# Handing the packed Q/K/V PSUM bank from the Scalar engine to the Vector engine in the attention front end of a DiT block kernel

A Trainium2 kernel in raw Bass, reviewed for correctness before it was run.

## The reference

~~~python
import numpy as np
import jax
import jax.numpy as jnp
def _softmax(x, axis=-1):
    return jax.nn.softmax(x, axis=axis)
def _gelu(x):
    return jax.nn.gelu(x, approximate=True)
def _silu(x):
    return jax.nn.silu(x)
def _sigmoid(x):
    return jax.nn.sigmoid(x)
def _layernorm(x, axis=-1, eps=1e-05):
    m = jnp.mean(x, axis=axis, keepdims=True)
    v = jnp.var(x, axis=axis, keepdims=True)
    return (x - m) / jnp.sqrt(v + eps)
def _scatter_add(tgt, idx, src, axis=0):
    return tgt.at[idx].add(src)
def _segment_sum(src, seg, n):
    return jax.ops.segment_sum(src, seg, n)
kernel_name = 'mk_cond_seq_d1_seqx_r8_fb9be7'
def setup_inputs(seed: int=0):
    np.random.seed(seed)
    _w = jnp.asarray
    def _rec_inputs():
        import jax
        import jax.numpy as jnp
        _rk = jax.random.key(seed)
        x = -0.0003482 + 1 * jax.random.normal(jax.random.fold_in(_rk, 1), (32, 128, 144), jnp.float32)
        _lenS = 128 - jax.random.randint(jax.random.fold_in(_rk, 7), (32,), 0, max(1, 128 // 4) + 1, jnp.int32)
        _lenS2 = 128 - jax.random.randint(jax.random.fold_in(_rk, 8), (32,), 0, max(1, 128 // 4) + 1, jnp.int32)
        cond_1152 = -0.00342701 + 1.00097 * jax.random.normal(jax.random.fold_in(_rk, 11), (32, 144), jnp.float32)
        return (x, cond_1152)
    x, cond_1152 = _rec_inputs()
    def _L0_cond_setup():
        import jax, jax.numpy as jnp
        import numpy as np
        B, T, D, H = (64, 32, 144, 16)
        HD = D // H
        EPS = 1e-06
        def _ln(x):
            mu = jnp.mean(x, axis=-1, keepdims=True)
            var = jnp.var(x, axis=-1, keepdims=True)
            return (x - mu) * jax.lax.rsqrt(var + EPS)
        def _modulate(x, shift, scale):
            return x * (1.0 + scale[:, None, :]) + shift[:, None, :]
        def _attn(x, Wq, Wk, Wv, Wp, bp):
            b, t, d = x.shape
            q = (x @ Wq).reshape(b, t, H, HD).transpose(0, 2, 1, 3)
            k = (x @ Wk).reshape(b, t, H, HD).transpose(0, 2, 1, 3)
            v = (x @ Wv).reshape(b, t, H, HD).transpose(0, 2, 1, 3)
            scores = jnp.einsum('bhqd,bhkd->bhqk', q, k) / np.sqrt(HD)
            mask = jnp.triu(jnp.ones((t, t), bool), k=1)
            scores = jnp.where(mask, -jnp.inf, scores)
            w = jax.nn.softmax(scores, axis=-1)
            ctx = jnp.einsum('bhqk,bhkd->bhqd', w, v).transpose(0, 2, 1, 3).reshape(b, t, d)
            return ctx @ Wp + bp
        def _mlp(x, W1, b1, W2, b2):
            return jax.nn.silu(x @ W1 + b1) @ W2 + b2
        key = jax.random.key(seed)
        ks = jax.random.split(key, 12)
        s = lambda fan_in: 1.0 / np.sqrt(fan_in)
        return {'x': jax.random.normal(ks[0], (B, T, D), jnp.float32), 'c': jax.random.normal(ks[1], (B, D), jnp.float32), 'Wq': jax.random.normal(ks[2], (D, D), jnp.float32) * s(D), 'Wk': jax.random.normal(ks[3], (D, D), jnp.float32) * s(D), 'Wv': jax.random.normal(ks[4], (D, D), jnp.float32) * s(D), 'Wp': jax.random.normal(ks[5], (D, D), jnp.float32) * s(D), 'bp': jnp.zeros((D,), jnp.float32), 'W1': jax.random.normal(ks[6], (D, 4 * D), jnp.float32) * s(D), 'b1': jnp.zeros((4 * D,), jnp.float32), 'W2': jax.random.normal(ks[7], (4 * D, D), jnp.float32) * s(4 * D), 'b2': jnp.zeros((D,), jnp.float32), 'Wa': jax.random.normal(ks[8], (D, 6 * D), jnp.float32) * s(D), 'ba': jnp.zeros((6 * D,), jnp.float32)}
    _L0_cond_all = _L0_cond_setup()
    _L0_cond_in = {k: v for k, v in _L0_cond_all.items() if k in ('Wq', 'Wk', 'Wv', 'Wp', 'bp', 'W1', 'b1', 'W2', 'b2', 'Wa', 'ba')}
    del _L0_cond_all
    return {'x': x, 'cond_1152': cond_1152, 'L0_cond_Wq': _L0_cond_in['Wq'], 'L0_cond_Wk': _L0_cond_in['Wk'], 'L0_cond_Wv': _L0_cond_in['Wv'], 'L0_cond_Wp': _L0_cond_in['Wp'], 'L0_cond_bp': _L0_cond_in['bp'], 'L0_cond_W1': _L0_cond_in['W1'], 'L0_cond_b1': _L0_cond_in['b1'], 'L0_cond_W2': _L0_cond_in['W2'], 'L0_cond_b2': _L0_cond_in['b2'], 'L0_cond_Wa': _L0_cond_in['Wa'], 'L0_cond_ba': _L0_cond_in['ba']}
def reference(x, cond_1152, L0_cond_Wq, L0_cond_Wk, L0_cond_Wv, L0_cond_Wp, L0_cond_bp, L0_cond_W1, L0_cond_b1, L0_cond_W2, L0_cond_b2, L0_cond_Wa, L0_cond_ba):
    import jax
    import jax.numpy as jnp
    def _L0_cond_ref(x, c, Wq, Wk, Wv, Wp, bp, W1, b1, W2, b2, Wa, ba):
        import jax, jax.numpy as jnp
        import numpy as np
        B, T, D, H = (64, 32, 144, 16)
        HD = D // H
        EPS = 1e-06
        def _ln(x):
            mu = jnp.mean(x, axis=-1, keepdims=True)
            var = jnp.var(x, axis=-1, keepdims=True)
            return (x - mu) * jax.lax.rsqrt(var + EPS)
        def _modulate(x, shift, scale):
            return x * (1.0 + scale[:, None, :]) + shift[:, None, :]
        def _attn(x, Wq, Wk, Wv, Wp, bp):
            b, t, d = x.shape
            q = (x @ Wq).reshape(b, t, H, HD).transpose(0, 2, 1, 3)
            k = (x @ Wk).reshape(b, t, H, HD).transpose(0, 2, 1, 3)
            v = (x @ Wv).reshape(b, t, H, HD).transpose(0, 2, 1, 3)
            scores = jnp.einsum('bhqd,bhkd->bhqk', q, k) / np.sqrt(HD)
            mask = jnp.triu(jnp.ones((t, t), bool), k=1)
            scores = jnp.where(mask, -jnp.inf, scores)
            w = jax.nn.softmax(scores, axis=-1)
            ctx = jnp.einsum('bhqk,bhkd->bhqd', w, v).transpose(0, 2, 1, 3).reshape(b, t, d)
            return ctx @ Wp + bp
        def _mlp(x, W1, b1, W2, b2):
            return jax.nn.silu(x @ W1 + b1) @ W2 + b2
        mod = jax.nn.silu(c) @ Wa + ba
        sh_msa, sc_msa, g_msa, sh_mlp, sc_mlp, g_mlp = jnp.split(mod, 6, axis=1)
        x = x + g_msa[:, None, :] * _attn(_modulate(_ln(x), sh_msa, sc_msa), Wq, Wk, Wv, Wp, bp)
        x = x + g_mlp[:, None, :] * _mlp(_modulate(_ln(x), sh_mlp, sc_mlp), W1, b1, W2, b2)
        return x
    x = _L0_cond_ref(x, cond_1152, L0_cond_Wq, L0_cond_Wk, L0_cond_Wv, L0_cond_Wp, L0_cond_bp, L0_cond_W1, L0_cond_b1, L0_cond_W2, L0_cond_b2, L0_cond_Wa, L0_cond_ba)
    return x
_drawn_inputs = setup_inputs
def setup_inputs(seed=0):
    import zlib
    import numpy as np
    out = dict(_drawn_inputs(seed))
    spreads = {'L0_cond_bp': (0.0, 0.1),
     'L0_cond_b1': (0.0, 0.1),
     'L0_cond_b2': (0.0, 0.1),
     'L0_cond_ba': (0.0, 0.1)}
    factors = {}
    for name, (base, spread) in spreads.items():
        noise = np.random.default_rng([zlib.crc32(name.encode()), seed]).standard_normal(out[name].shape)
        drawn = base * np.exp(spread * noise) if base else spread * noise
        out[name] = jnp.asarray(drawn.astype(out[name].dtype))
    for name, factor in factors.items():
        out[name] = (out[name] * factor).astype(out[name].dtype)
    return out
~~~

## The kernel before

This version failed with a data race:

~~~text
PsumBankConflict: PSUM bank conflict (core 0): DVE READ(bank1) and the earlier Activation READ(bank1) both use PSUM bank 1, partitions 0-31, and nothing orders them: the earlier instruction is Activation instruction #8 and engine DVE is only synchronized with Activation instructions through #7. Two engines may not access one 2048-byte PSUM bank within the same 32-partition quadrant at the same time, reads included and whether or not their bytes overlap (here partitions 0-127 on Activation and 0-127 on DVE): the bank is one single-ported RAM per partition and the hardware does not arbitrate. On trn2 the NEFF runs to completion and NRT reports TRAINIUM_NC_ERROR_TYPE_PSUM_COLLISION (NRT_EXEC_COMPLETED_WITH_ERR, code 1004), a colliding read can return corrupted data and a colliding Activation or DVE write is mostly dropped; measured for every pairing of a PE write, an Activation read or write and a DVE read or write in one block, clean across quadrants and across banks. Order the two with a semaphore wait, or put them on different banks. (neuron-cc's scheduler fences such pairs, in a pass concourse does not run; Tile serializes the accesses to each PSUM bank.)
Prior Instruction I-550 : ACT TensorCopy out=[dt.float32@vx0_set:[[160, 128], [10, 16], [1, 9]]] in=[dt.float32@bank1_set+288:[[512, 128], [1, 144]]]  update:S[v_ready]++1
[cut]
~~~

~~~python
from contextlib import ExitStack
import numpy as np
import concourse.bass as bass
from concourse import mybir
F32 = mybir.dt.float32
F32R = mybir.dt.float32r
BF16 = mybir.dt.bfloat16
ALU = mybir.AluOpType
ACT = mybir.ActivationFunctionType
AX = mybir.AxisListType
NB, T, D = 32, 128, 144
H = 16
HD = D // H
FF = 4 * D
EPS = 1e-6
SCALE = float(1.0 / np.sqrt(HD))
KA = 128
KB = D - KA
HH = H // 2
FC = (FF + 127) // 128
FL = FF - (FC - 1) * 128
MASKED = -3.0e38
Y_LO_B, Y_HI_B, Y_LO_A = D, D + KB, D + 2 * KB
YW = D + 2 * KB + KA
HS = 64
def slots(q, k):
    return q * HD, H * HS + (k - q) * HD
def build(nc, x, cond, Wq, Wk, Wv, Wp, bp, W1, b1, W2, b2, Wa, ba, out):
    mod_dram = nc.dram_tensor("modulation", [NB, 6 * D], F32, kind="Internal").ap()
    ctx = ExitStack()
    with ctx:
        def sb(name, shape, dt=F32):
            return ctx.enter_context(nc.sbuf_tensor(name, shape, dt))
        def sem(name):
            return ctx.enter_context(nc.semaphore(name))
        def view(t, offset, dims, parts=128):
            width = int(np.prod(t.shape[1:]))
            return bass.AP(t, offset, [[width, parts], *dims])
        def slot_pair(p, q, k):
            offset, step = slots(q, k)
            return view(stack[p], offset, [[step, 2], [HS, H], [1, HD]])
        identf = sb("identf", [128, 128])
        identb = sb("identb", [128, 128], BF16)
        mask = sb("mask", [128, 128], BF16)
        pick = sb("pick", [128, HH, 128], BF16)
        wqkv = sb("wqkv", [128, 3 * D])
        wqkv_tail = sb("wqkv_tail", [3 * KB, 3 * D])
        w1 = sb("w1", [128, FF])
        w1_tail = sb("w1_tail", [3 * KB, FF])
        wqkv_hi = sb("wqkv_hi", [128, 3 * D], F32R)
        wqkv_lo = sb("wqkv_lo", [128, 3 * D], F32R)
        wqkv_rest = sb("wqkv_rest", [3 * KB, 3 * D], F32R)
        w1_hi = sb("w1_hi", [128, FF], F32R)
        w1_lo = sb("w1_lo", [128, FF], F32R)
        w1_rest = sb("w1_rest", [3 * KB, FF], F32R)
        wp_a = sb("wp_a", [128, D])
        wp_b = sb("wp_b", [KB + 1, D])
        w2 = sb("w2", [128, FC, D])
        b1c = sb("b1c", [128, FC])
        wa_a = sb("wa_a", [128, 6 * D])
        wa_b = sb("wa_b", [KB + 1, 6 * D])
        cond_sb = sb("cond_sb", [NB, D])
        cond_silu = sb("cond_silu", [NB, D + 1])
        condT = sb("condT", [128, 2, NB])
        mod = sb("mod", [NB, 6 * D])
        xr = sb("xr", [128, NB, D])
        st1 = sb("st1", [128, NB, 6])
        st2 = sb("st2", [128, NB, 6])
        mv = sb("mv", [128, NB, 2])
        ve = sb("ve", [128, NB])
        sd = sb("sd", [128, NB])
        rsd = sb("rsd", [128, NB])
        rstd = sb("rstd", [128, NB])
        nmr = sb("nmr", [128, NB])
        bcm = [sb(f"bcm{p}", [128, 2 * D]) for p in range(2)]
        bcg = [sb(f"bcg{p}", [128, D]) for p in range(2)]
        tn = [sb(f"tn{p}", [128, D]) for p in range(2)]
        ts = [sb(f"ts{p}", [128, D]) for p in range(2)]
        ym = [sb(f"ym{p}", [128, D]) for p in range(2)]
        y3 = [sb(f"y3{p}", [128, YW], F32R) for p in range(2)]
        yT = [sb(f"yT{p}", [128, 3, 256], F32R) for p in range(2)]
        stack = [sb(f"stack{p}", [128, 2 * H * HS], BF16) for p in range(2)]
        resid = [sb(f"resid{p}", [128, 2 * D]) for p in range(2)]
        vx = [sb(f"vx{p}", [128, H, HD + 1]) for p in range(2)]
        qkT = [sb(f"qkT{p}", [128, 2, HH, 128], BF16) for p in range(2)]
        mx = sb("mx", [128, 2, HH])
        mm = [sb(f"mm{h}", [128, 128], BF16) for h in range(2)]
        mT = [sb(f"mT{h}", [128, 128], BF16) for h in range(2)]
        P = [sb(f"P{h}", [128, HH, 128]) for h in range(2)]
        ctxT = sb("ctxT", [128, 4, 128])
        rden = sb("rden", [128, H])
        ctxn = sb("ctxn", [128, D + 1])
        backT = sb("backT", [128, 2, 128])
        gated = sb("gated", [128, D])
        hT = [sb(f"hT{p}", [128, FC, 256]) for p in range(2)]
        gated2 = [sb(f"gated2{t}", [128, D]) for t in range(2)]
        bank = [ctx.enter_context(nc.psum_tensor(f"bank{i}", [128, 512], F32)) for i in range(8)]
        B_XT, B_QKV, B_QKT, B_CTX = 0, 1, 2, 7
        S_BANK = (3, 4)
        ST_BANK = (5, 6)
        H_BANK = (2, 3, 4, 7, 2)
        s = {n: sem(n) for n in (
            "x_in0 x_in1 x_in2 x_in3 cond_in wa_in wqkv_in w1_in wp_in w2_in b1_in "
            "mod_out bcm_in0 bcm_in1 bcg_in0 bcg_in1 out_done "
            "consts vconsts cond_act cond_T condT_ev mod_mm mod_ev weights "
            "stats aggr ve_ready sd_ready nchain norm_ready "
            "t_ready scaled ym_ready yhi_ready y_ready xT_done yT_ready qkv_done hi_ready v_ready qkv_read resid_ready "
            "mid_ready stack_ready dup_ready qT_done kT_done qTev kTev "
            "s_done max_done mhi mm_ready mT_done mT_ev st_done exp_done p_ready pv_done "
            "ctxT_ev tok_done rden_ready ctxn_ready back_done back_ev wp_done gated_ready gated_read x1_ready stats2 "
            "bc2_in0 bc2_in1 t2_ready scaled2 ym2_ready yhi2_ready y2_ready xT2_done yT2_ready w1_done silu_done w2_done "
            "gated2_ready result_ready").split()}
        def wait(eng, name, value):
            if not (isinstance(value, int) and value <= 0):
                eng.wait_ge(s[name], value)
        def later(i, p, d):
            return i + (p + d) // 2, (p + d) % 2
        def sequences(eng, step):
            step(0, 0, False, True, True)
            with eng.Fori(0, (NB - 4) // 2) as i:
                step(i, 1, True, True, True)
                step(i + 1, 0, True, True, True)
            for b in range(NB - 3, NB):
                step(b // 2, b % 2, True, b + 1 < NB, b + 2 < NB)
        XG = NB // 4
        NPAIR = NB // 2
        block = ctx.enter_context(nc.Block())
        @block.sync
        def _(sp):
            sp.dma_start(cond_sb[:, :], cond).then_inc(s["cond_in"], 16)
            xv = x.rearrange("b t d -> t b d")
            sp.dma_start(xr[:, 0:XG, :], xv[:, 0:XG, :]).then_inc(s["x_in0"], 16)
            sp.dma_start(wa_a[:, :], Wa[0:KA, :]).then_inc(s["wa_in"], 16)
            sp.dma_start(wa_b[0:KB, :], Wa[KA:D, :]).then_inc(s["wa_in"], 16)
            sp.dma_start(wa_b[KB:KB + 1, :], ba.unsqueeze(0)).then_inc(s["wa_in"], 16)
            for g in range(1, 4):
                sp.dma_start(xr[:, g * XG:(g + 1) * XG, :], xv[:, g * XG:(g + 1) * XG, :])\
                    .then_inc(s[f"x_in{g}"], 16)
            for n, w in enumerate((Wq, Wk, Wv)):
                sp.dma_start(wqkv[:, n * D:(n + 1) * D], w[0:KA, :]).then_inc(s["wqkv_in"], 16)
                for r in range(3):
                    sp.dma_start(wqkv_tail[r * KB:(r + 1) * KB, n * D:(n + 1) * D], w[KA:D, :])\
                        .then_inc(s["wqkv_in"], 16)
            sp.dma_start(wp_a[:, :], Wp[0:KA, :]).then_inc(s["wp_in"], 16)
            sp.dma_start(wp_b[0:KB, :], Wp[KA:D, :]).then_inc(s["wp_in"], 16)
            sp.dma_start(wp_b[KB:KB + 1, :], bp.unsqueeze(0)).then_inc(s["wp_in"], 16)
            sp.dma_start(w1[:, :], W1[0:KA, :]).then_inc(s["w1_in"], 16)
            for r in range(3):
                sp.dma_start(w1_tail[r * KB:(r + 1) * KB, :], W1[KA:D, :]).then_inc(s["w1_in"], 16)
            sp.dma_start(w2[:, 0:FC - 1, :], W2[0:(FC - 1) * 128, :].rearrange("(c p) d -> p c d", p=128))\
                .then_inc(s["w2_in"], 16)
            sp.dma_start(w2[0:FL, FC - 1, :], W2[(FC - 1) * 128:FF, :]).then_inc(s["w2_in"], 16)
            sp.dma_start(w2[FL:FL + 1, FC - 1, :], b2.unsqueeze(0)).then_inc(s["w2_in"], 16)
            with nc.allow_non_contiguous_dma(reason="the bias of the hidden layer, one element a partition"):
                sp.dma_start(b1c[:, 0:FC - 1], b1[0:(FC - 1) * 128].rearrange("(c p) -> p c", p=128))\
                    .then_inc(s["b1_in"], 16)
                sp.dma_start(b1c[0:FL, FC - 1:FC], b1[(FC - 1) * 128:FF].unsqueeze(1)).then_inc(s["b1_in"], 16)
            wait(sp, "mod_ev", 3)
            sp.dma_start(mod_dram, mod[:, :]).then_inc(s["mod_out"], 16)
            wait(sp, "mod_out", 16)
            def row(b, lo, n):
                return mod_dram[bass.ds(b, 1), lo:lo + n].to_broadcast([128, n]) if not isinstance(b, int) \
                    else mod_dram[b:b + 1, lo:lo + n].to_broadcast([128, n])
            def load_modulation(i, p):
                b = 2 * i + p
                wait(sp, "ym_ready", b - 1)
                sp.dma_start(bcm[p][:, :], row(b, 0, 2 * D)).then_inc(s[f"bcm_in{p}"], 16)
            def step(i, p, tail, front, ahead):
                b = 2 * i + p
                if ahead:
                    load_modulation(*later(i, p, 2))
                wait(sp, "gated_read", b - 1)
                sp.dma_start(bcg[p][:, :], row(b, 2 * D, D)).then_inc(s[f"bcg_in{p}"], 16)
            load_modulation(0, 0)
            load_modulation(0, 1)
            sequences(sp, step)
            def load2(j, t):
                b = 2 * j + t
                wait(sp, "ym2_ready", b - 1)
                sp.dma_start(bcm[t][:, :], row(b, 3 * D, 2 * D)).then_inc(s[f"bc2_in{t}"], 16)
            def gate2(j, t):
                b = 2 * j + t
                wait(sp, "gated2_ready", b - 1)
                sp.dma_start(bcg[t][:, :], row(b, 5 * D, D)).then_inc(s[f"bcg_in{t}"], 16)
            wait(sp, "ym_ready", NB)
            wait(sp, "gated_read", NB)
            load2(0, 0)
            load2(0, 1)
            def pair2(j, last):
                if not last:
                    load2(j + 1, 0)
                    load2(j + 1, 1)
                gate2(j, 0)
                gate2(j, 1)
            pair2(0, False)
            with sp.Fori(1, NPAIR - 1) as j:
                pair2(j, False)
                wait(sp, "result_ready", 2 * j)
                sp.dma_start(out.rearrange("b t d -> t b d")[:, bass.ds(2 * j - 2, 2), :],
                             xr[:, bass.ds(2 * j - 2, 2), :]).then_inc(s["out_done"], 16)
            pair2(NPAIR - 1, True)
            for j in (NPAIR - 2, NPAIR - 1):
                wait(sp, "result_ready", 2 * j + 2)
                sp.dma_start(out.rearrange("b t d -> t b d")[:, 2 * j:2 * j + 2, :],
                             xr[:, 2 * j:2 * j + 2, :]).then_inc(s["out_done"], 16)
            wait(sp, "out_done", 16 * NPAIR)
        @block.gpsimd
        def _(pool):
            g = nc.gpsimd
            g.memset(identf[:, :], 0.0)
            g.memset(identb[:, :], 0.0)
            g.memset(mask[:, :], 0.0)
            g.memset(pick[:, :, :], 0.0)
            g.memset(vx[0][:, :, :], 1.0)
            g.memset(vx[1][:, :, :], 1.0)
            g.memset(mm[0][:, :], 0.0)
            g.memset(mm[1][:, :], 0.0)
            g.memset(stack[0][:, :], 0.0)
            g.memset(stack[1][:, :], 0.0)
            g.memset(ctxn[:, D:D + 1], 1.0).then_inc(s["consts"], 1)
            wait(pool, "consts", 1)
            for m in (identf, identb):
                g.affine_select(out=m[:, :], in_=m[:, :], compare_op=ALU.not_equal, fill=1.0, base=0,
                                pattern=[[-1, 128]], channel_multiplier=1)
            g.affine_select(out=mask[:, :], in_=mask[:, :], compare_op=ALU.is_ge, fill=MASKED, base=0,
                            pattern=[[-1, 128]], channel_multiplier=1)
            g.affine_select(out=pick[:, :, :], in_=pick[:, :, :], compare_op=ALU.not_equal, fill=-1.0,
                            base=0, pattern=[[-1, HH], [0, 128]], channel_multiplier=1)\
                .then_inc(s["consts"], 1)
            wait(pool, "consts", 2)
            g.affine_select(out=pick[:, :, :], in_=pick[:, :, :], compare_op=ALU.not_equal, fill=-1.0,
                            base=-HH, pattern=[[-1, HH], [0, 128]], channel_multiplier=1)\
                .then_inc(s["consts"], 1)
            def standing():
                pool.nop(nofuse=True)
            def modulate(b, p, ready, arrived, count, scaled, ym_ready, yhi, y_ready, used, used_count):
                wait(pool, arrived, count)
                wait(pool, ready, b + 1)
                g.tensor_tensor(ts[p][:, :], tn[p][:, :], bcm[p][:, D:2 * D], ALU.mult).then_inc(s[scaled], 1)
                wait(pool, scaled, b + 1)
                g.tensor_tensor(ym[p][:, :], ts[p][:, :], bcm[p][:, 0:D], ALU.add).then_inc(s[ym_ready], 1)
                wait(pool, ym_ready, b + 1)
                wait(pool, used, used_count)
                standing()
                g.tensor_scalar(y3[p][:, 0:D], ym[p][:, :], 1.0, 0.0, ALU.mult, ALU.add).then_inc(s[yhi], 1)
                g.tensor_scalar(y3[p][:, Y_HI_B:Y_HI_B + KB], ym[p][:, KA:D], 1.0, 0.0, ALU.mult, ALU.add)
                wait(pool, yhi, b + 1)
                g.tensor_tensor(y3[p][:, Y_LO_B:Y_LO_B + KB], ym[p][:, KA:D], y3[p][:, KA:D].bitcast(F32),
                                ALU.subtract)
                g.tensor_tensor(y3[p][:, Y_LO_A:YW], ym[p][:, 0:KA], y3[p][:, 0:KA].bitcast(F32), ALU.subtract)\
                    .then_inc(s[y_ready], 1)
            def modulate1(i, p):
                b = 2 * i + p
                modulate(b, p, "t_ready", f"bcm_in{p}", 16 * i + 16, "scaled", "ym_ready", "yhi_ready", "y_ready",
                         "xT_done", b - 1)
            def split(i, p):
                b = 2 * i + p
                wait(pool, "resid_ready", b + 1)
                standing()
                r = view(resid[p], 0, [[D, 2], [HD, H], [1, HD]])
                mid = slot_pair(p, 2, 2)
                g.tensor_scalar(mid, r, 1.0, 0.0, ALU.mult, ALU.add).then_inc(s["mid_ready"], 1)
                g.tensor_scalar(slot_pair(p, 3, 1), r, 1.0, 0.0, ALU.mult, ALU.add)
                wait(pool, "mid_ready", b + 1)
                g.tensor_tensor(slot_pair(p, 5, 4), r, mid, ALU.subtract).then_inc(s["stack_ready"], 1)
            def select(i, p, h):
                b = 2 * i + p
                wait(pool, "exp_done", 2 * b + h + 1)
                standing()
                g.affine_select(out=P[h][:, :, :], in_=P[h][:, :, :], compare_op=ALU.is_ge, fill=0.0,
                                base=0, pattern=[[0, HH], [1, 128]], channel_multiplier=-1)\
                    .then_inc(s["p_ready"], 1)
            modulate1(0, 0)
            modulate1(0, 1)
            split(0, 0)
            def step(i, p, tail, front, ahead):
                if tail:
                    select(*later(i, p, -1), 1)
                if ahead:
                    modulate1(*later(i, p, 2))
                if front:
                    split(*later(i, p, 1))
                select(i, p, 0)
            sequences(pool, step)
            select(NPAIR - 1, 1, 1)
            def modulate2(j):
                for t in range(2):
                    b = 2 * j + t
                    modulate(b, t, "t2_ready", f"bc2_in{t}", 16 * j + 16, "scaled2", "ym2_ready", "yhi2_ready",
                             "y2_ready", "xT2_done", b - 1)
            modulate2(0)
            with pool.Fori(1, NPAIR) as j:
                modulate2(j)
        @block.scalar
        def _(act):
            a = nc.scalar
            wait(act, "vconsts", 1)
            wait(act, "cond_in", 16)
            a.activation(cond_silu[:, 0:D], cond_sb[:, :], ACT.Silu).then_inc(s["cond_act"], 1)
            wait(act, "cond_T", 1)
            a.copy(condT[:, 0, :], bank[0][:, 0:NB])
            a.copy(condT[0:KB + 1, 1, :], bank[0][0:KB + 1, NB:2 * NB]).then_inc(s["condT_ev"], 1)
            wait(act, "ve_ready", 1)
            a.activation(sd[:, :], ve[:, :], ACT.Sqrt).then_inc(s["sd_ready"], 1)
            def evacuate_y(i, p):
                b = 2 * i + p
                wait(act, "xT_done", b + 1)
                a.copy(yT[p][:, 0:2, 0:128], bank[B_XT][:, 0:256].rearrange("p (c t) -> p c t", c=2))
                a.copy(yT[p][0:3 * KB, 2, 0:128], bank[B_XT][0:3 * KB, 256:384]).then_inc(s["yT_ready"], 1)
            def evacuate_qkv(i, p):
                b = 2 * i + p
                wait(act, "qkv_done", b + 1)
                wait(act, "kT_done", b - 1)
                a.copy(slot_pair(p, 0, 0),
                       bank[B_QKV][:, 0:2 * D].rearrange("p (w h d) -> p w h d", w=2, h=H))\
                    .then_inc(s["hi_ready"], 1)
                wait(act, "pv_done", 2 * b - 2)
                a.copy(vx[p][:, :, 0:HD], bank[B_QKV][:, 2 * D:3 * D].rearrange("p (h d) -> p h d", h=H))\
                    .then_inc(s["v_ready"], 1)
            def evacuate_mT(i, p, h):
                b = 2 * i + p
                wait(act, "mT_done", 2 * b + h + 1)
                wait(act, "st_done", 2 * b + h - 1)
                a.copy(mT[h][:, :], bank[B_XT][:, 384:448].bitcast(BF16)).then_inc(s["mT_ev"], 1)
            def exponentials(i, p, h):
                b = 2 * i + p
                wait(act, "st_done", 2 * b + h + 1)
                wait(act, "pv_done", 2 * b + h - 1)
                for n, k in enumerate(ST_BANK):
                    last = a.activation(P[h][:, n * HH // 2:(n + 1) * HH // 2, :],
                                        bank[k][:, :].rearrange("p (h t) -> p h t", t=128), ACT.Exp, scale=SCALE)
                last.then_inc(s["exp_done"], 1)
            def evacuate_ctx(i, p):
                b = 2 * i + p
                wait(act, "pv_done", 2 * b + 2)
                wait(act, "tok_done", b)
                a.copy(ctxT[:, :, :], bank[B_CTX][:, :].rearrange("p (g t) -> p g t", t=128))\
                    .then_inc(s["ctxT_ev"], 1)
            def evacuate_back(i, p):
                b = 2 * i + p
                wait(act, "back_done", b + 1)
                wait(act, "wp_done", b)
                a.copy(backT[:, 0, :], bank[B_CTX][:, 0:128])
                a.copy(backT[0:KB + 1, 1, :], bank[B_CTX][0:KB + 1, 128:256]).then_inc(s["back_ev"], 1)
            evacuate_y(0, 0)
            evacuate_qkv(0, 0)
            def step(i, p, tail, front, ahead):
                if front:
                    evacuate_y(*later(i, p, 1))
                if tail:
                    evacuate_ctx(*later(i, p, -1))
                if front:
                    evacuate_qkv(*later(i, p, 1))
                evacuate_mT(i, p, 0)
                exponentials(i, p, 0)
                evacuate_mT(i, p, 1)
                if tail:
                    evacuate_back(*later(i, p, -1))
                exponentials(i, p, 1)
            sequences(act, step)
            evacuate_ctx(NPAIR - 1, 1)
            evacuate_back(NPAIR - 1, 1)
            wait(act, "ve_ready", 2)
            a.activation(sd[:, :], ve[:, :], ACT.Sqrt).then_inc(s["sd_ready"], 1)
            wait(act, "b1_in", 32)
            def hidden(j, q):
                for c in range(FC):
                    n = 128 if c < FC - 1 else FL
                    wait(act, "w1_done", FC * j + c + 1)
                    if c == 0:
                        wait(act, "w2_done", 2 * j - 2)
                    a.activation(hT[q][0:n, c, :], bank[H_BANK[c]][0:n, 0:256], ACT.Silu,
                                 bias=b1c[0:n, c:c + 1]).then_inc(s["silu_done"], 1)
            hidden(0, 0)
            with act.Fori(0, (NPAIR - 2) // 2) as k:
                hidden(2 * k + 1, 1)
                hidden(2 * k + 2, 0)
            hidden(NPAIR - 1, 1)
        @block.vector
        def _(dve):
            v = nc.vector
            v.memset(cond_silu[:, D:D + 1], 1.0)
            for q in range(2):
                v.memset(hT[q][FL:FL + 1, FC - 1, :], 1.0)
            v.memset(bank[B_CTX][:, :], 0.0).then_inc(s["vconsts"], 1)
            for n in range(4):
                wait(dve, f"x_in{n}", 16)
                with dve.Fori(n * XG, (n + 1) * XG) as b:
                    v.bn_stats(st1[:, bass.ds(b, 1), :], xr[:, bass.ds(b, 1), :]).then_inc(s["stats"], 1)
            def aggregate(st, nstats, done, times):
                wait(dve, nstats, NB)
                for b in range(NB):
                    last = v.bn_aggr(mv[:, b, :], st[:, b, :])
                last.then_inc(s["aggr"], 1)
                wait(dve, "aggr", times)
                v.tensor_scalar(ve[:, :], mv[:, :, 1], EPS, None, ALU.add).then_inc(s["ve_ready"], 1)
            def inverse_deviation(times):
                base = 4 * (times - 1)
                wait(dve, "sd_ready", times)
                v.reciprocal(rsd[:, :], sd[:, :]).then_inc(s["nchain"], 1)
                wait(dve, "nchain", base + 1)
                v.tensor_tensor(rsd[:, :], rsd[:, :], ve[:, :], ALU.mult).then_inc(s["nchain"], 1)
                wait(dve, "nchain", base + 2)
                v.tensor_tensor(rsd[:, :], rsd[:, :], sd[:, :], ALU.add).then_inc(s["nchain"], 1)
                wait(dve, "nchain", base + 3)
                v.reciprocal(rstd[:, :], rsd[:, :]).then_inc(s["nchain"], 1)
                wait(dve, "nchain", base + 4)
                v.tensor_scalar(rstd[:, :], rstd[:, :], 2.0, None, ALU.mult).then_inc(s["norm_ready"], 1)
                wait(dve, "norm_ready", 2 * times - 1)
                v.scalar_tensor_tensor(out=nmr[:, :], in0=mv[:, :, 0], scalar=-1.0, in1=rstd[:, :],
                                       op0=ALU.mult, op1=ALU.mult).then_inc(s["norm_ready"], 1)
                wait(dve, "norm_ready", 2 * times)
            wait(dve, "mod_mm", 1)
            for n in range(2):
                v.tensor_copy(mod[:, n * 3 * D:(n + 1) * 3 * D], bank[1 + n][0:NB, 0:3 * D]).then_inc(s["mod_ev"], 1)
            wait(dve, "mod_ev", 2)
            v.tensor_scalar(mod[:, :].rearrange("p (n d) -> p n d", n=6)[:, 1:5:3, :],
                            mod[:, :].rearrange("p (n d) -> p n d", n=6)[:, 1:5:3, :], 1.0, None, ALU.add)\
                .then_inc(s["mod_ev"], 1)
            aggregate(st1, "stats", "aggr", 1)
            wait(dve, "wqkv_in", 12 * 16)
            v.tensor_copy(wqkv_hi[:, :], wqkv[:, :])
            v.tensor_copy(wqkv_rest[:, :], wqkv_tail[:, :]).then_inc(s["weights"], 1)
            wait(dve, "weights", 1)
            v.tensor_tensor(wqkv_lo[:, :], wqkv[:, :], wqkv_hi[:, :].bitcast(F32), ALU.subtract)
            v.tensor_tensor(wqkv_rest[2 * KB:3 * KB, :], wqkv_tail[2 * KB:3 * KB, :],
                            wqkv_rest[2 * KB:3 * KB, :].bitcast(F32), ALU.subtract).then_inc(s["weights"], 1)
            inverse_deviation(1)
            def normalize(b, p, name, used):
                wait(dve, used, b - 1)
                v.tensor_scalar(tn[p][:, :], xr[:, b, :] if isinstance(b, int) else xr[:, bass.ds(b, 1), :],
                                rstd[:, bass.ds(b, 1)], nmr[:, bass.ds(b, 1)], ALU.mult, ALU.add)\
                    .then_inc(s[name], 1)
            def residuals(i, p):
                b = 2 * i + p
                wait(dve, "hi_ready", b + 1)
                wait(dve, "stack_ready", b - 1)
                hi = slot_pair(p, 0, 0)
                v.tensor_tensor(resid[p][:, :].rearrange("p (w h d) -> p w h d", w=2, h=H),
                                bank[B_QKV][:, 0:2 * D].rearrange("p (w h d) -> p w h d", w=2, h=H),
                                hi, ALU.subtract).then_inc(s["resid_ready"], 1)
                v.tensor_copy(slot_pair(p, 1, 3), hi)
                v.tensor_copy(slot_pair(p, 4, 5), hi).then_inc(s["dup_ready"], 1)
            def maxima(i, p, h):
                b = 2 * i + p
                wait(dve, "s_done", 2 * b + h + 1)
                for n, k in enumerate(S_BANK):
                    last = v.tensor_reduce(mx[:, h, n * HH // 2:(n + 1) * HH // 2],
                                           bank[k][:, :].rearrange("p (h t) -> p h t", t=128), AX.X, ALU.max)
                last.then_inc(s["max_done"], 1)
                wait(dve, "max_done", 2 * b + h + 1)
                wait(dve, "mT_done", 2 * b + h - 1)
                v.tensor_copy(mm[h][:, 0:HH], mx[:, h, :]).then_inc(s["mhi"], 1)
                wait(dve, "mhi", 2 * b + h + 1)
                v.tensor_tensor(mm[h][:, HH:2 * HH], mx[:, h, :], mm[h][:, 0:HH], ALU.subtract)\
                    .then_inc(s["mm_ready"], 1)
            def evacuate_T(i, p, w):
                b = 2 * i + p
                wait(dve, ("qT_done", "kT_done")[w], b + 1)
                wait(dve, "st_done", 2 * b - 2)
                v.tensor_copy(qkT[p][:, w, :, :], bank[B_QKT][:, :].bitcast(BF16)
                              .rearrange("p (j t) -> p j t", t=128)).then_inc(s[("qTev", "kTev")[w]], 1)
            def divide(i, p):
                b = 2 * i + p
                tok = bank[B_CTX][:, :].rearrange("p (h c) -> p h c", c=32)
                wait(dve, "tok_done", b + 1)
                v.reciprocal(rden[:, :], tok[:, :, HD]).then_inc(s["rden_ready"], 1)
                wait(dve, "rden_ready", b + 1)
                wait(dve, "back_done", b)
                v.tensor_tensor(ctxn[:, 0:D].rearrange("p (h d) -> p h d", d=HD), tok[:, :, 0:HD],
                                rden[:, :].unsqueeze(2).to_broadcast([128, H, HD]), ALU.mult)\
                    .then_inc(s["ctxn_ready"], 1)
            def add_attention(i, p):
                b = 2 * i + p
                wait(dve, "wp_done", b + 1)
                wait(dve, f"bcg_in{p}", 16 * i + 16)
                v.tensor_tensor(gated[:, :], bank[B_CTX][:, 0:D], bcg[p][:, :], ALU.mult)\
                    .then_inc(s["gated_read"], 1)
                wait(dve, "gated_read", b + 1)
                row = xr[:, bass.ds(b, 1), :]
                v.tensor_tensor(row, row, gated[:, :].unsqueeze(1), ALU.add).then_inc(s["x1_ready"], 1)
                wait(dve, "x1_ready", b + 1)
                v.bn_stats(st2[:, bass.ds(b, 1), :], row).then_inc(s["stats2"], 1)
            normalize(0, 0, "t_ready", "scaled")
            normalize(1, 1, "t_ready", "scaled")
            residuals(0, 0)
            evacuate_T(0, 0, 0)
            evacuate_T(0, 0, 1)
            def step(i, p, tail, front, ahead):
                if ahead:
                    ia, pa = later(i, p, 2)
                    normalize(2 * ia + pa, pa, "t_ready", "scaled")
                maxima(i, p, 0)
                if front:
                    residuals(*later(i, p, 1))
                maxima(i, p, 1)
                if tail:
                    divide(*later(i, p, -1))
                if front:
                    evacuate_T(*later(i, p, 1), 0)
                if tail:
                    add_attention(*later(i, p, -1))
                if front:
                    evacuate_T(*later(i, p, 1), 1)
            sequences(dve, step)
            divide(NPAIR - 1, 1)
            add_attention(NPAIR - 1, 1)
            aggregate(st2, "stats2", "aggr", 2)
            wait(dve, "w1_in", 4 * 16)
            v.tensor_copy(w1_hi[:, :], w1[:, :])
            v.tensor_copy(w1_rest[:, :], w1_tail[:, :]).then_inc(s["weights"], 1)
            wait(dve, "weights", 3)
            v.tensor_tensor(w1_lo[:, :], w1[:, :], w1_hi[:, :].bitcast(F32), ALU.subtract)
            v.tensor_tensor(w1_rest[2 * KB:3 * KB, :], w1_tail[2 * KB:3 * KB, :],
                            w1_rest[2 * KB:3 * KB, :].bitcast(F32), ALU.subtract).then_inc(s["weights"], 1)
            inverse_deviation(2)
            wait(dve, "y_ready", NB)
            def normalize2(j):
                for t in range(2):
                    normalize(2 * j + t, t, "t2_ready", "scaled2")
            def evacuate_y2(j, q):
                for t in range(2):
                    b = 2 * j + t
                    wait(dve, "xT2_done", b + 1)
                    if t == 0:
                        wait(dve, "w1_done", FC * j - FC)
                    v.tensor_copy(yT[q][:, 0:2, t * 128:(t + 1) * 128],
                                  bank[t][:, 0:256].rearrange("p (c t) -> p c t", c=2))
                    v.tensor_copy(yT[q][0:3 * KB, 2, t * 128:(t + 1) * 128], bank[t][0:3 * KB, 256:384])\
                        .then_inc(s["yT2_ready"], 1)
            def add_mlp(j):
                for t in range(2):
                    b = 2 * j + t
                    wait(dve, "w2_done", b + 1)
                    wait(dve, f"bcg_in{t}", 16 * (NPAIR + 1) + 16 * j)
                    v.tensor_tensor(gated2[t][:, :], bank[5 + t][:, 0:D], bcg[t][:, :], ALU.mult)\
                        .then_inc(s["gated2_ready"], 1)
                for t in range(2):
                    b = 2 * j + t
                    wait(dve, "gated2_ready", b + 1)
                    row = xr[:, bass.ds(b, 1), :]
                    v.tensor_tensor(row, row, gated2[t][:, :].unsqueeze(1), ALU.add).then_inc(s["result_ready"], 1)
            normalize2(0)
            evacuate_y2(0, 0)
            normalize2(1)
            def pair(j, q, front, ahead):
                if front:
                    evacuate_y2(j + 1, 1 - q)
                if ahead:
                    normalize2(j + 2)
                add_mlp(j)
            with dve.Fori(0, (NPAIR - 2) // 2) as k:
                pair(2 * k, 0, True, True)
                pair(2 * k + 1, 1, True, True)
            pair(NPAIR - 2, 0, True, False)
            pair(NPAIR - 1, 1, False, False)
        @block.tensor
        def _(pe):
            mmul = nc.tensor.matmul
            tr = nc.tensor.transpose
            wait(pe, "consts", 3)
            wait(pe, "cond_act", 1)
            tr(bank[0][:, 0:NB], cond_silu[:, 0:KA], identf[0:NB, 0:NB])
            tr(bank[0][0:KB + 1, NB:2 * NB], cond_silu[:, KA:D + 1], identf[0:NB, 0:NB]).then_inc(s["cond_T"], 1)
            wait(pe, "condT_ev", 1)
            wait(pe, "wa_in", 48)
            for n in range(2):
                cols = slice(n * 3 * D, (n + 1) * 3 * D)
                mmul(bank[1 + n][0:NB, 0:3 * D], condT[:, 0, :], wa_a[:, cols], start=True, stop=False)
                last = mmul(bank[1 + n][0:NB, 0:3 * D], condT[0:KB + 1, 1, :], wa_b[:, cols],
                            start=False, stop=True)
            last.then_inc(s["mod_mm"], 1)
            def transpose_y(dst, src):
                tr(dst[:, 0:128], src[:, 0:KA].bitcast(F32), identf[:, :])
                tr(dst[:, 128:256], src[:, Y_LO_A:YW].bitcast(F32), identf[:, :])
                return tr(dst[0:3 * KB, 256:384], src[:, KA:KA + 3 * KB].bitcast(F32), identf[:, :])
            def front_x(i, p):
                b = 2 * i + p
                wait(pe, "y_ready", b + 1)
                wait(pe, "mT_ev", 2 * b - 2)
                transpose_y(bank[B_XT], y3[p]).then_inc(s["xT_done"], 1)
            def front_qkv(i, p):
                b = 2 * i + p
                wait(pe, "yT_ready", b + 1)
                wait(pe, "resid_ready", b)
                wait(pe, "v_ready", b)
                dst = bank[B_QKV][:, 0:3 * D]
                mmul(dst, yT[p][:, 0, 0:128], wqkv_hi[:, :], start=True, stop=False)
                mmul(dst, yT[p][:, 0, 0:128], wqkv_lo[:, :], start=False, stop=False)
                mmul(dst, yT[p][:, 1, 0:128], wqkv_hi[:, :], start=False, stop=False)
                mmul(dst, yT[p][0:3 * KB, 2, 0:128], wqkv_rest[:, :], start=False, stop=True)\
                    .then_inc(s["qkv_done"], 1)
            def front_T(i, p, w):
                b = 2 * i + p
                if w == 0:
                    wait(pe, "stack_ready", b + 1)
                    wait(pe, "dup_ready", b + 1)
                    wait(pe, "kTev", b)
                else:
                    wait(pe, "qTev", b + 1)
                dst = bank[B_QKT][:, :].bitcast(BF16)
                for j in range(HH):
                    src = stack[p][:, (w * H + 2 * j) * HS:(w * H + 2 * j + 2) * HS]
                    last = tr(dst[:, j * 128:(j + 1) * 128], src, identb[:, :])
                last.then_inc(s[("qT_done", "kT_done")[w]], 1)
            def operand(p, w, head):
                r = 64 * (head % 2)
                return qkT[p][r:r + 64, w, head // 2, :]
            def scores_by_query(i, p, h):
                b = 2 * i + p
                if h == 0:
                    wait(pe, "kTev", b + 1)
                wait(pe, "max_done", 2 * b + h)
                for n, k in enumerate(S_BANK):
                    mmul(bank[k][:, :].rearrange("p (h t) -> p h t", t=128), identb[:, :],
                         mask[:, :].unsqueeze(1).to_broadcast([128, HH // 2, 128]),
                         start=True, stop=False, skip_group_check=True)
                for n, k in enumerate(S_BANK):
                    for c in range(HH // 2):
                        head = h * HH + 2 * c + n
                        last = mmul(bank[k][:, c * 128:(c + 1) * 128], operand(p, 0, head), operand(p, 1, head),
                                    start=False, stop=True, skip_group_check=True)
                last.then_inc(s["s_done"], 1)
            def transpose_m(i, p, h):
                b = 2 * i + p
                wait(pe, "mm_ready", 2 * b + h + 1)
                wait(pe, "mT_ev", 2 * b + h)
                if h == 0:
                    wait(pe, "yT_ready", b + 1)
                tr(bank[B_XT][:, 384:448].bitcast(BF16), mm[h][:, :], identb[:, :]).then_inc(s["mT_done"], 1)
            def scores_by_key(i, p, h):
                b = 2 * i + p
                wait(pe, "mT_ev", 2 * b + h + 1)
                wait(pe, "exp_done", 2 * b + h)
                for n, k in enumerate(ST_BANK):
                    for c in range(HH // 2):
                        mmul(bank[k][:, c * 128:(c + 1) * 128], pick[:, n * HH // 2 + c, :], mT[h][:, :],
                             start=(c == 0), stop=False, skip_group_check=True)
                for n, k in enumerate(ST_BANK):
                    for c in range(HH // 2):
                        head = h * HH + 2 * c + n
                        last = mmul(bank[k][:, c * 128:(c + 1) * 128], operand(p, 1, head), operand(p, 0, head),
                                    start=False, stop=True, skip_group_check=True)
                last.then_inc(s["st_done"], 1)
            def weigh(i, p, h):
                b = 2 * i + p
                wait(pe, "p_ready", 2 * b + h + 1)
                if h == 0:
                    wait(pe, "gated_read", b)
                for g in range(2):
                    for q in range(4):
                        head = h * HH + 4 * g + q
                        slot = (head % 2) * (HH // 2) + (head % HH) // 2
                        last = mmul(bank[B_CTX][32 * q:32 * q + HD + 1, (2 * h + g) * 128:(2 * h + g + 1) * 128],
                                    vx[p][:, head, :], P[h][:, slot, :], start=True, stop=True)
                last.then_inc(s["pv_done"], 1)
            def context_by_token(i, p):
                b = 2 * i + p
                wait(pe, "ctxT_ev", b + 1)
                for g in range(4):
                    last = tr(bank[B_CTX][:, g * 128:(g + 1) * 128], ctxT[:, g, :], identf[:, :])
                last.then_inc(s["tok_done"], 1)
            def context_back(i, p):
                b = 2 * i + p
                wait(pe, "ctxn_ready", b + 1)
                tr(bank[B_CTX][:, 0:128], ctxn[:, 0:KA], identf[:, :])
                tr(bank[B_CTX][0:KB + 1, 128:256], ctxn[:, KA:D + 1], identf[:, :]).then_inc(s["back_done"], 1)
            def project(i, p):
                b = 2 * i + p
                wait(pe, "back_ev", b + 1)
                mmul(bank[B_CTX][:, 0:D], backT[:, 0, :], wp_a[:, :], start=True, stop=False)
                mmul(bank[B_CTX][:, 0:D], backT[0:KB + 1, 1, :], wp_b[:, :], start=False, stop=True)\
                    .then_inc(s["wp_done"], 1)
            wait(pe, "mod_ev", 2)
            front_x(0, 0)
            wait(pe, "weights", 2)
            front_qkv(0, 0)
            front_T(0, 0, 0)
            front_T(0, 0, 1)
            wait(pe, "wp_in", 48)
            def step(i, p, tail, front, ahead):
                scores_by_query(i, p, 0)
                if front:
                    front_x(*later(i, p, 1))
                if tail:
                    weigh(*later(i, p, -1), 1)
                if front:
                    front_qkv(*later(i, p, 1))
                scores_by_query(i, p, 1)
                if tail:
                    context_by_token(*later(i, p, -1))
                if front:
                    wait(pe, "yT_ready", 2 * i + p + 2)
                transpose_m(i, p, 0)
                scores_by_key(i, p, 0)
                if tail:
                    context_back(*later(i, p, -1))
                transpose_m(i, p, 1)
                if front:
                    front_T(*later(i, p, 1), 0)
                scores_by_key(i, p, 1)
                if tail:
                    project(*later(i, p, -1))
                if front:
                    front_T(*later(i, p, 1), 1)
                weigh(i, p, 0)
            sequences(pe, step)
            last = (NPAIR - 1, 1)
            weigh(*last, 1)
            context_by_token(*last)
            context_back(*last)
            project(*last)
            wait(pe, "weights", 4)
            wait(pe, "w2_in", 48)
            def front_x2(j):
                for t in range(2):
                    b = 2 * j + t
                    wait(pe, "y2_ready", b + 1)
                    wait(pe, "yT2_ready", b - 1)
                    transpose_y(bank[t], y3[t]).then_inc(s["xT2_done"], 1)
            def expand(j, q):
                wait(pe, "yT2_ready", 2 * j + 2)
                for c in range(FC):
                    n = 128 if c < FC - 1 else FL
                    f = slice(c * 128, c * 128 + n)
                    dst = bank[H_BANK[c]][0:n, 0:256]
                    wait(pe, "silu_done", FC * j + 1 if c == FC - 1 else FC * (j - 1) + (FC if c == 0 else c + 1))
                    mmul(dst, w1_hi[:, f], yT[q][:, 0, :], start=True, stop=False)
                    mmul(dst, w1_hi[:, f], yT[q][:, 1, :], start=False, stop=False)
                    mmul(dst, w1_lo[:, f], yT[q][:, 0, :], start=False, stop=False)
                    mmul(dst, w1_rest[:, f], yT[q][0:3 * KB, 2, :], start=False, stop=True)\
                        .then_inc(s["w1_done"], 1)
            def contract(j, q):
                for t in range(2):
                    b = 2 * j + t
                    wait(pe, "gated2_ready", b - 1)
                    for c in range(FC):
                        n = 128 if c < FC - 1 else FL + 1
                        if t == 0:
                            wait(pe, "silu_done", FC * j + c + 1)
                        last = mmul(bank[5 + t][:, 0:D], hT[q][0:n, c, t * 128:(t + 1) * 128], w2[0:n, c, :],
                                    start=(c == 0), stop=(c == FC - 1))
                    last.then_inc(s["w2_done"], 1)
            def pair(j, q, front):
                expand(j, q)
                if front:
                    front_x2(j + 1)
                contract(j, q)
            front_x2(0)
            pair(0, 0, True)
            with pe.Fori(0, (NPAIR - 2) // 2) as k:
                pair(2 * k + 1, 1, True)
                pair(2 * k + 2, 0, True)
            pair(NPAIR - 1, 1, False)
_INS = ['x', 'cond_1152', 'L0_cond_Wq', 'L0_cond_Wk', 'L0_cond_Wv', 'L0_cond_Wp', 'L0_cond_bp', 'L0_cond_W1',
        'L0_cond_b1', 'L0_cond_W2', 'L0_cond_b2', 'L0_cond_Wa', 'L0_cond_ba']
def kernel(**inputs):
    import numpy as _np
    import concourse.bacc as _bacc
    from concourse import mybir as _mybir
    from concourse.bass_utils import run_bass_kernel_spmd as _run
    nc = _bacc.Bacc("TRN2", target_bir_lowering=False, num_devices=1)
    arrays, args = {}, []
    for name in _INS:
        a = _np.ascontiguousarray(inputs[name])
        arrays[f"in_{name}"] = a
        args.append(nc.dram_tensor(f"in_{name}", a.shape, _mybir.dt.from_np(a.dtype), kind="ExternalInput").ap())
    out = nc.dram_tensor("out", (NB, T, D), F32, kind="ExternalOutput").ap()
    build(nc, *args, out)
    r = _run(nc, [arrays], core_ids=[0])
    return r.results[0]["out"]
~~~

## The change

The kernel runs a conditioned transformer block as hand-synchronised engine streams. Q, K and V of one sequence share PSUM bank 1; the Scalar engine copies out the bf16 high part of Q and K and then V, and the Vector engine subtracts the high part to obtain the residual. This revision drops the `hi_ready` semaphore and makes the Vector engine wait on `v_ready`, which is raised after the Scalar engine's last read of the bank. The two engines then read bank 1 one after the other.

~~~diff
--- before.py
+++ after.py
@@ -103,9 +103,9 @@
             "x_in0 x_in1 x_in2 x_in3 cond_in wa_in wqkv_in w1_in wp_in w2_in b1_in "
             "mod_out bcm_in0 bcm_in1 bcg_in0 bcg_in1 out_done "
             "consts vconsts cond_act cond_T condT_ev mod_mm mod_ev weights "
             "stats aggr ve_ready sd_ready nchain norm_ready "
-            "t_ready scaled ym_ready yhi_ready y_ready xT_done yT_ready qkv_done hi_ready v_ready qkv_read resid_ready "
+            "t_ready scaled ym_ready yhi_ready y_ready xT_done yT_ready qkv_done v_ready qkv_read resid_ready "
             "mid_ready stack_ready dup_ready qT_done kT_done qTev kTev "
             "s_done max_done mhi mm_ready mT_done mT_ev st_done exp_done p_ready pv_done "
             "ctxT_ev tok_done rden_ready ctxn_ready back_done back_ev wp_done gated_ready gated_read x1_ready stats2 "
             "bc2_in0 bc2_in1 t2_ready scaled2 ym2_ready yhi2_ready y2_ready xT2_done yT2_ready w1_done silu_done w2_done "
@@ -311,10 +311,9 @@
                 b = 2 * i + p
                 wait(act, "qkv_done", b + 1)
                 wait(act, "kT_done", b - 1)
                 a.copy(slot_pair(p, 0, 0),
-                       bank[B_QKV][:, 0:2 * D].rearrange("p (w h d) -> p w h d", w=2, h=H))\
-                    .then_inc(s["hi_ready"], 1)
+                       bank[B_QKV][:, 0:2 * D].rearrange("p (w h d) -> p w h d", w=2, h=H))
                 wait(act, "pv_done", 2 * b - 2)
                 a.copy(vx[p][:, :, 0:HD], bank[B_QKV][:, 2 * D:3 * D].rearrange("p (h d) -> p h d", h=H))\
                     .then_inc(s["v_ready"], 1)
             def evacuate_mT(i, p, h):
@@ -432,9 +431,9 @@
                                 rstd[:, bass.ds(b, 1)], nmr[:, bass.ds(b, 1)], ALU.mult, ALU.add)\
                     .then_inc(s[name], 1)
             def residuals(i, p):
                 b = 2 * i + p
-                wait(dve, "hi_ready", b + 1)
+                wait(dve, "v_ready", b + 1)
                 wait(dve, "stack_ready", b - 1)
                 hi = slot_pair(p, 0, 0)
                 v.tensor_tensor(resid[p][:, :].rearrange("p (w h d) -> p w h d", w=2, h=H),
                                 bank[B_QKV][:, 0:2 * D].rearrange("p (w h d) -> p w h d", w=2, h=H),
~~~

## The check

The check is the build for the chip, then a run in the instruction-level simulator with its race detector on. The run must end, and the outputs must be finite and agree with the reference within bounds. The ways it can end:

A. it passes
B. a data race: two accesses to the same memory (SBUF, PSUM or DRAM) that nothing orders, a PSUM bank conflict among them
C. a semaphore race: a wait that different increments can meet, or an increment or clear that is not ordered with a wait and can change what the wait sees
D. deadlock or hang: instructions wait on each other for ever, whether the build finds the cycle, the simulator stops, or the run times out
E. NaN or inf turns up in an output or on the way
F. wrong values: finite, but they differ from the reference by more than the check allows
G. a read of memory that was never written or still holds another tile's data, or an access out of bounds
H. the build refuses the kernel: no space, an operand or instruction that the hardware rules do not allow, or a check of the builder such as low-precision accumulation
I. the chip stops the program with an error

## The review, before the run

**Bank 1, the changed place.** The PE writes it in `front_qkv`, ACT reads it twice in `evacuate_qkv`, and DVE reads it in `residuals`.
- DVE now has `wait(dve, "v_ready", b + 1)`. `v_ready` is raised once per sequence, on the second ACT copy, so the count after sequence b is b+1.
- ACT runs in order, so this covers the first copy too, and `hi` in `stack[p]` is visible to DVE. The earlier tool message counts synchronisation by ACT instruction number, which agrees.
- The next PE write waits `resid_ready` b and `v_ready` b. The next ACT read comes behind that PE write through `qkv_done`.
- No reference to `hi_ready` is left; `yhi_ready` and `yhi2_ready` are different names.

**Can the later signal deadlock?** The V copy waits `pv_done` 2b-2. For sequence b+1 in step b that is 2b, raised by `weigh(b-1, 1)`.
- The PE issues that `weigh` before `front_qkv(b+1)`. ACT has already waited for the same 2b in `evacuate_ctx(b-1)`, so the new wait adds no dependency.
- Step 0 has value 0 and the prologue -2, and both are skipped.
- A walk of step b through PE, DVE, ACT, Pool and SP finds every wait met by earlier work. For example, `front_T(b+1, 0)` needs `stack_ready` b+2, from `split(b+1)`, from `resid_ready` b+2, from `v_ready` b+2, from `qkv_done` b+2.

**Other banks in attention.** The earlier run stopped at ACT instruction 8, so everything later needs its own check.
- Bank 0 (PE, ACT): `front_x(b+1)` waits `mT_ev` 2b, which follows `evacuate_y(b)` on ACT. `front_x(1)` has no such wait, but `front_qkv(0)` already waited `yT_ready` 1. `transpose_m(b, 0)` sits behind `yT_ready` b+2.
- Bank 2 (PE, DVE): `kTev` b and `qTev` b+1 alternate.
- Banks 3 and 4 (PE, DVE): `max_done` 2b+h. Head parity keeps one row tile per bank.
- Banks 5 and 6 (PE, ACT): `exp_done` 2b+h.
- Bank 7 (all three): `pv_done`, `ctxT_ev`, `tok_done`, `ctxn_ready`, `back_done`, `back_ev`, `wp_done` and `gated_read` form one chain. ACT and DVE always have a PE write between them.

**Change of phase.** `wait(pe, "weights", 4)` follows `add_attention` of the last sequence on DVE, which frees bank 7. `mT_ev` 64, `dup_ready` 32, `mm_ready` 64 and `p_ready` 64 free banks 0, 1, 3/4 and 5/6. In the MLP, ACT reads banks 2, 3, 4, 7 and DVE reads 0, 1, 5, 6. Bank 2 serves two chunks, and chunk 4 waits `FC * j + 1`.

**Buffers used again.** `vx` by `pv_done` 2b-2; `stack` by `kT_done` b-1; `resid` by `stack_ready` b-1; `P` by `pv_done` 2b+h-1; `mT` by `st_done` 2b+h-1; `mm` by `mT_done` 2b+h-1; `hT` by `w2_done` 2j-2. Each equals the count after its last reader.

**DMA counts.** `bcg_in` reaches 256 in phase one, and phase two waits 16·17+16j. Output DMAs number 14+2=16, matching `16 * NPAIR`. Each modulation semaphore has at most one transfer in flight.

**Layouts and numerics.** Query slots hi, hi, mid, mid, hi, lo meet key slots hi, mid, mid, hi, lo, hi, giving the six intended products. The mask is finite at -3.0e38. Unmasked future scores reach `Exp` but should stay far below overflow before `affine_select` zeroes them. Bank 7 is cleared before ACT reads its unwritten rows. The ST banks clear written-bits only at `c == 0`, so later columns overwrite and then accumulate.

**Least trust.** After `resid_ready`, DVE's two duplicate copies and Pool's `split` write `stack[p]` with no order between them. Their 9-element slots are disjoint (q slots 1, 4 against 2, 3, 5; k slots 3, 5 against 2, 1, 4), so only a detector coarser than bytes would object. The long untested tail after the old failure is the other risk.

Chances: A 80%, B 7%, C 2%, D 2%, E 1%, F 4%, G 1%, H 2%, I 1%.

Forecast: A

## The result

The version failed with a data race.

~~~text
RaceCondition: Single-core race (core 0)
WRITE(gated20) without proper synchronization with prior op READ(gated20) which is DVE instruction #750, but this WRITE is only synchronized with DVE instructions through #749.
Prior Instruction I-1485 : DVE TensorTensor out=[dt.float32@xr_set:R[DVE_tmp_1490][[4608, 128], [1, 144]]] in=[dt.float32@xr_set:R[DVE_tmp_1490][[4608, 128], [1, 144]], dt.float32@gated20_set:[[144, 128], [1, 144]]] op=AluOpType.add  update:S[result_ready]++1
Current Instruction I-1555 : DVE TensorTensor wait:S[bcg_in0]>=R[DVE_tmp_1552] out=[dt.float32@gated20_set:[[144, 128], [1, 144]]] in=[dt.float32@bank5_set:[[512, 128], [1, 144]], dt.float32@bcg0_set:[[144, 128], [1, 144]]] op=AluOpType.mult  update:S[gated2_ready]++1
~~~

## The repair

A later version passed the same check. Against the failing version:

~~~diff
--- before.py
+++ after.py
@@ -532,6 +532,7 @@
                     b = 2 * j + t
                     wait(dve, "w2_done", b + 1)
                     wait(dve, f"bcg_in{t}", 16 * (NPAIR + 1) + 16 * j)
+                    wait(dve, "result_ready", b - 1)
                     v.tensor_tensor(gated2[t][:, :], bank[5 + t][:, 0:D], bcg[t][:, :], ALU.mult)\
                         .then_inc(s["gated2_ready"], 1)
                 for t in range(2):
@@ -548,9 +549,11 @@
                 if ahead:
                     normalize2(j + 2)
                 add_mlp(j)
-            with dve.Fori(0, (NPAIR - 2) // 2) as k:
-                pair(2 * k, 0, True, True)
+            pair(0, 0, True, True)
+            with dve.Fori(0, (NPAIR - 4) // 2) as k:
                 pair(2 * k + 1, 1, True, True)
+                pair(2 * k + 2, 0, True, True)
+            pair(NPAIR - 3, 1, True, True)
             pair(NPAIR - 2, 0, True, False)
             pair(NPAIR - 1, 1, False, False)
         @block.tensor
~~~

## Which parts matter

Each of these was run through the same check:

- only the part of the repair at lines 551 to 554 (from `with dve.Fori(0, (NPAIR - 2) // 2) as k:`) of the failing version: failed with a data race, as before

## Why

**The fault.** It lies in `add_mlp`, which the change did not touch. The line `v.tensor_tensor(gated2[t][:, :], bank[5 + t][:, 0:D], bcg[t][:, :], ALU.mult)` overwrites `gated2[t]`. The last reader of that buffer is the add of the pair before, which raises `result_ready`. No Vector-engine wait names `result_ready`; only the sync engine waits on it, before it sends results out. The reuse is therefore a write after a read on one engine that no semaphore orders.

**The numbers.** The Vector engine's instructions can be counted from 1. There are 690 up to the end of the attention half. The second `aggregate` adds 33, the w1 split 4 and `inverse_deviation(2)` 6, which gives 733. `normalize2(0)`, `evacuate_y2(0)` and `normalize2(1)` bring it to 741.

Pair 0, in trip k=0, starts with `evacuate_y2(1)` (742 to 745) and `normalize2(2)` (746 and 747). Its multiplies are #748 and #749, and its adds are #750 and #751. The add into sequence 0 reads `gated2[0]`, and it is the #750 of the message. The next write of `gated2[0]` is pair 1's first multiply, #758, in the same trip.

**Why "through #749".** The add #751 waits `gated2_ready` 2, which #749 raises. Nothing the engine waits on before #758 reaches further:
- `bcg_in0` at 288 comes from `gate2(1, 0)`, which waited `gated2_ready` 1. The sync engine's first `result_ready` wait stands after `pair2(1)`.
- `w2_done` 3 comes from `contract(1)`, which waited `gated2_ready` 1.
- `xT2_done` 5 and 6 and `scaled2` 5 and 6 go back to `normalize2(2)`, #746 and #747.
- `w1_done` 5 comes from `expand(0)`, which waited `yT2_ready` 2, #739.

In the general pair j+1, the sync engine's wait before `gate2(j + 1, 0)` has reached only `result_ready` 2j. The write needs 2j+1, so each later pair is short by one as well.

**Why it appears now.** `add_mlp` reads the same in the version before, whose run stopped at a Vector-engine read in conflict with Activation instruction #8. That is the V copy, counted the same way. This run went past that point with no report on bank 1, so the edit to `v_ready` did its work and uncovered an older fault.

**The repair.** `wait(dve, "result_ready", b - 1)` supplies the missing order. The reader of `gated2[t]` two sequences earlier, b-2, raises `result_ready` to b-1. Pair 1 waits for 1 and then 2, which are #750 and #751. The wait orders the write behind the read, for both buffers, so it is a real edge and not a way round the checker.

The rest of the repair takes pair 0 out of the loop. The pairs stay 0 to 15 with the same `q`: one peeled, 6 trips over pairs 1 to 12, then 13, 14 and 15. Run alone, this part failed with a data race as before, so it does not remove the fault. Its visible effect is that pair 0's thresholds, -1 and 0, become Python integers, which `wait` skips. Inside the loop they would be register expressions and the test `isinstance(value, int)` would not catch them.

The wait line without the peel was not run. The evidence does not settle what a threshold of -1 held in a register would do.

## On a chip

Harm on a chip is unlikely, though nothing shown measures this write-after-read case. The Trainium skill's page "VectorE: DVE Perf Modes" shows real stale data for a same-engine read-after-write with no wait, and reports that one intervening Vector instruction removes it. At the reported write seven instructions, #751 to #757, stand between the read and the overwrite in an in-order queue; before the last pair's write, with no `evacuate_y2` or `normalize2` ahead of it, only one does. The objection is therefore mainly the checker's.

## The review in hindsight

The part on bank 1 was right, and this run got past it. The miss is in "**Buffers used again.**" The list covers `vx`, `stack`, `resid`, `P`, `mT`, `mm` and `hT`, and closes with "Each equals the count after its last reader." `gated2` is not in it, so the sentence held only for the buffers listed. Every wait it quotes guards against a reader on another engine. Buffers that the Vector engine alone writes and reads, such as `gated2`, were not examined, as if program order settled them.

Two things in the code would have shown it. A search for `result_ready` finds increments on the Vector engine and waits only on the sync engine. In `add_attention`, the twin buffer `gated` is covered, because the engine waits `x1_ready` before `bn_stats`; `add_mlp` has no such wait.

The review did name "The long untested tail after the old failure" as a risk, yet gave data races 7% and did not trace the multiply-and-add loop there.

## What to carry to other kernels

When an earlier run stopped at its first race, treat all code after that point as unchecked, even where the diff does not touch it. List every buffer and find a wait that covers its last reader before each overwrite, including buffers that one engine both writes and reads: in this report the race detector did not accept program order on the Vector engine as synchronisation. A semaphore raised by an engine's reads but never waited on, directly or through another engine, before that engine's next write is a sign of such a gap. When a wait of the form b-1 goes into a runtime loop, work out its threshold on the first trip.
